# Edge-loop semaphore handshakes: counts started one ahead on five engine-to-engine semaphore groups, and a new semaphore for handing the row buffers back to ScalarE

A Trainium2 kernel in raw Bass, reviewed for correctness before it was run.

## The reference

~~~python
import numpy as np
import jax
import jax.numpy as jnp
def _softmax(x, axis=-1):
    return jax.nn.softmax(x, axis=axis)
def _gelu(x):
    return jax.nn.gelu(x, approximate=True)
def _silu(x):
    return jax.nn.silu(x)
def _sigmoid(x):
    return jax.nn.sigmoid(x)
def _layernorm(x, axis=-1, eps=1e-05):
    m = jnp.mean(x, axis=axis, keepdims=True)
    v = jnp.var(x, axis=axis, keepdims=True)
    return (x - m) / jnp.sqrt(v + eps)
def _scatter_add(tgt, idx, src, axis=0):
    return tgt.at[idx].add(src)
def _segment_sum(src, seg, n):
    return jax.ops.segment_sum(src, seg, n)
kernel_name = 'mk_gnn_ffn_d1_gnn_r8_a0ba56'
def setup_inputs(seed: int=0):
    np.random.seed(seed)
    _w = jnp.asarray
    def _rec_inputs():
        import jax
        import jax.numpy as jnp
        _gk = jax.random.key(seed)
        x = -6.415e-05 + 1 * jax.random.normal(jax.random.fold_in(_gk, 1), (1250, 512), jnp.float32)
        _s = jax.random.randint(jax.random.fold_in(_gk, 2), (10000,), 0, 1250, jnp.int32)
        _d = jax.random.randint(jax.random.fold_in(_gk, 3), (10000,), 0, 1250, jnp.int32)
        _loop = jnp.arange(1250, dtype=jnp.int32)
        src = jnp.concatenate([_s, _d, _loop])
        dst = jnp.concatenate([_d, _s, _loop])
        _o = jnp.argsort(dst, stable=True)
        src = src[_o]
        dst = dst[_o]
        edge_attr_512 = -8.16379e-05 + 0.999858 * jax.random.normal(jax.random.fold_in(_gk, 12), (21250, 512), jnp.float32)
        return (x, src, dst, edge_attr_512)
    x, src, dst, edge_attr_512 = _rec_inputs()
    def _L0_gnn_setup():
        import jax, jax.numpy as jnp
        import numpy as np
        N_NODES = 2500
        N_EDGES = 25000
        N_SEG = 16
        EXTENT = 32
        N_PATHS = 64
        OP_SIZE = N_SEG * EXTENT
        key = jax.random.key(seed)
        k1, k2, k3, k4, k5, k6 = jax.random.split(key, 6)
        x_nodes = jax.random.normal(k1, (N_NODES, OP_SIZE), dtype=jnp.float32)
        x_edges = jax.random.normal(k2, (N_EDGES, OP_SIZE), dtype=jnp.float32)
        path_coeffs = jax.random.normal(k3, (N_PATHS,), dtype=jnp.float32)
        src = jax.random.randint(k4, (N_EDGES,), 0, N_NODES, dtype=jnp.int64)
        dst = jax.random.randint(k5, (N_EDGES,), 0, N_NODES, dtype=jnp.int64)
        path_indices = jax.random.randint(k6, (N_PATHS, 3), 0, N_SEG, dtype=jnp.int64)
        return {'x_nodes': x_nodes, 'x_edges': x_edges, 'path_coeffs': path_coeffs, 'src': src, 'dst': dst, 'path_indices': path_indices}
    _L0_gnn_all = _L0_gnn_setup()
    _L0_gnn_in = {k: v for k, v in _L0_gnn_all.items() if k in ('path_coeffs', 'path_indices')}
    del _L0_gnn_all
    def _L0_ffn_setup():
        import jax, jax.numpy as jnp
        import numpy as np
        FP8_MAX = 448.0
        K, N = (512, 512)
        key = jax.random.key(seed)
        kx, kw = jax.random.split(key)
        x = jax.random.normal(kx, (8, 1024, K), dtype=jnp.float32)
        weight = jax.random.normal(kw, (K, N), dtype=jnp.float32) * 0.02
        return {'x': x, 'weight': weight}
    _L0_ffn_all = _L0_ffn_setup()
    _L0_ffn_in = {k: v for k, v in _L0_ffn_all.items() if k in ('weight',)}
    del _L0_ffn_all
    return {'x': x, 'src': src, 'dst': dst, 'edge_attr_512': edge_attr_512, 'L0_gnn_path_coeffs': _L0_gnn_in['path_coeffs'], 'L0_gnn_path_indices': _L0_gnn_in['path_indices'], 'L0_ffn_weight': _L0_ffn_in['weight']}
def reference(x, src, dst, edge_attr_512, L0_gnn_path_coeffs, L0_gnn_path_indices, L0_ffn_weight):
    import jax
    import jax.numpy as jnp
    def _L0_gnn_ref(x_nodes, x_edges, path_coeffs, src, dst, path_indices):
        import jax, jax.numpy as jnp
        import numpy as np
        N_NODES = 2500
        N_EDGES = 25000
        N_SEG = 16
        EXTENT = 32
        N_PATHS = 64
        OP_SIZE = N_SEG * EXTENT
        n_nodes = x_nodes.shape[0]
        x1 = x_nodes[src].reshape(-1, N_SEG, EXTENT)
        x2 = x_edges.reshape(-1, N_SEG, EXTENT)
        i1, i2, i3 = (path_indices[:, 0], path_indices[:, 1], path_indices[:, 2])
        contrib = path_coeffs[None, :, None] * x1[:, i1, :] * x2[:, i2, :]
        edge_out = jnp.zeros((x2.shape[0], N_SEG, EXTENT), x_nodes.dtype).at[:, i3, :].add(contrib)
        out = jnp.zeros((n_nodes, OP_SIZE), x_nodes.dtype).at[dst].add(edge_out.reshape(-1, OP_SIZE))
        return out
    def _L0_ffn_ref(x, weight):
        import jax, jax.numpy as jnp
        import numpy as np
        FP8_MAX = 448.0
        K, N = (512, 512)
        B, S, _ = x.shape
        x2d = x.reshape(-1, K)
        x_amax = jnp.max(jnp.abs(x2d))
        x_scale = FP8_MAX / jnp.maximum(x_amax, 1e-12)
        x_fp8 = jnp.clip(x2d * x_scale, -FP8_MAX, FP8_MAX).astype(jnp.float8_e4m3fn)
        w_amax = jnp.max(jnp.abs(weight))
        w_scale = FP8_MAX / jnp.maximum(w_amax, 1e-12)
        w_fp8 = jnp.clip(weight.T * w_scale, -FP8_MAX, FP8_MAX).astype(jnp.float8_e4m3fn)
        res = jnp.matmul(x_fp8.astype(jnp.float32), w_fp8.astype(jnp.float32).T)
        out = res * (1.0 / x_scale * (1.0 / w_scale))
        return out.reshape(B, S, N).astype(x.dtype)
    x = x + _L0_gnn_ref(_layernorm(x, axis=-1), edge_attr_512, L0_gnn_path_coeffs, src, dst, L0_gnn_path_indices)
    x = x + _L0_ffn_ref(_layernorm(x, axis=-1)[None], L0_ffn_weight)[0]
    return x
_drawn_inputs = setup_inputs
def setup_inputs(seed=0):
    import zlib
    import numpy as np
    out = dict(_drawn_inputs(seed))
    spreads = {}
    factors = {}
    for name, (base, spread) in spreads.items():
        noise = np.random.default_rng([zlib.crc32(name.encode()), seed]).standard_normal(out[name].shape)
        drawn = base * np.exp(spread * noise) if base else spread * noise
        out[name] = jnp.asarray(drawn.astype(out[name].dtype))
    for name, factor in factors.items():
        out[name] = (out[name] * factor).astype(out[name].dtype)
    return out
~~~

## The kernel before

This version passed the check below.

~~~python
import concourse.bass as bass
from concourse import mybir
from concourse.alu_op_type import AluOpType as ALU
from contextlib import ExitStack
NODES, EDGES, DIM, PATHS = 1250, 21250, 512, 64
SEGS, EXT = 16, 32
P = 128
QUARTERS, EIGHTH = 4, 8
QCOLS = SEGS * EIGHTH
WIN = 32
WIN_TILES, GROUP_TILES = 3, 12
GROUP_WINS = GROUP_TILES // WIN_TILES
FULL_TILES = EDGES // P
TAIL = EDGES - FULL_TILES * P
GROUPS = -(-(FULL_TILES + 1) // GROUP_TILES)
TILES = GROUPS * GROUP_TILES
WINS = TILES // WIN_TILES
PAIRS = GROUPS // 2
MAIN_TILES = 10
CHUNK = 16
CHUNKS = PATHS // CHUNK
BODY_CHUNKS = 2 * CHUNKS
GEN_PASSES = -(-NODES // WIN)
TABLE_ROWS = NODES + WIN
NT = 10
LAST = NODES - (NT - 1) * P
FP8_MAX = 448.0
F32_ROUND = 1.5 * 2.0 ** 20
def gnn_ffn(nc, x, x_quarters, edges, src_t, dst_t, paths, i3_rep, coef_rep, weight_q,
            ident_c, cols_c, elem_c, out):
    fp32, bf16, i32 = mybir.dt.float32, mybir.dt.bfloat16, mybir.dt.int32
    ACT = mybir.ActivationFunctionType
    AX = mybir.AxisListType.X
    ctx = ExitStack()
    with ctx:
        def sb(name, shape, dt=fp32):
            return ctx.enter_context(nc.sbuf_tensor(name, shape, dt))
        def pb(name, shape, dt=fp32):
            return ctx.enter_context(nc.psum_tensor(name, shape, dt))
        def sem(name):
            return ctx.enter_context(nc.semaphore(name))
        xn_dram = nc.dram_tensor("xn_dram", [NODES, DIM], fp32, kind="Internal").ap()
        table = nc.dram_tensor("sum_table", [QUARTERS, TABLE_ROWS, QCOLS], fp32, kind="Internal").ap()
        x1 = [sb(f"x1_{b}", [P, GROUP_TILES, DIM]) for b in range(2)]
        x2 = [sb(f"x2_{b}", [P, GROUP_TILES, DIM]) for b in range(2)]
        prod = [sb(f"prod_{s}", [P, GROUP_TILES, CHUNK, EXT]) for s in range(2)]
        onehot = [sb(f"onehot_{b}", [P, GROUP_TILES, WIN]) for b in range(2)]
        src_slot = [sb(f"src_slot_{b}", [P, GROUP_TILES], i32) for b in range(2)]
        sums = [sb(f"sums_{s}", [P, GROUP_WINS, CHUNK * EIGHTH]) for s in range(2)]
        sums_T = [sb(f"sums_T_{s}", [P, GROUP_WINS, P]) for s in range(2)]
        rows = [sb(f"rows_{b}", [P, GROUP_WINS, QCOLS]) for b in range(2)]
        src_sb = sb("src_sb", [P, TILES], i32)
        dst_sb = sb("dst_sb", [P, TILES], i32)
        dst_f = sb("dst_f", [P, TILES])
        rel_near = sb("rel_near", [P, TILES])
        rel_far = sb("rel_far", [P, TILES])
        outside = sb("outside", [P, TILES])
        above = sb("above", [P, TILES])
        outside_n = sb("outside_n", [P, 1])
        far_flag = sb("far_flag", [1, 1], i32)
        row_near = sb("row_near", [1, WINS], i32)
        row_far_f = sb("row_far_f", [1, WINS])
        row_far = sb("row_far", [1, WINS], i32)
        paths_sb = sb("paths_sb", [1, PATHS, 3], i32)
        off_a = sb("off_a", [1, PATHS])
        packed_f = sb("packed_f", [1, PATHS])
        packed = sb("packed", [1, PATHS], i32)
        i3_sb = sb("i3_sb", [P, CHUNKS], i32)
        coef_sb = sb("coef_sb", [P, CHUNKS])
        i3_col = sb("i3_col", [P, CHUNKS])
        combine = sb("combine", [P, CHUNKS, QCOLS])
        ident = sb("ident", [P, P])
        ident_b = sb("ident_b", [P, P], bf16)
        cols = sb("cols", [P, P])
        elem = sb("elem", [P, 2])
        ones = sb("ones", [P, P])
        zeros = sb("zeros", [P, QCOLS])
        stats = sb("stats", [P, NT, 6])
        mv = sb("mv", [P, NT, 2])
        var_e = sb("var_e", [P, NT])
        std = sb("std", [P, NT])
        inv = sb("inv", [P, NT])
        quot = sb("quot", [P, NT])
        rstd = sb("rstd", [P, NT])
        wq = sb("wq", [P, QUARTERS, DIM], bf16)
        mx = sb("mx", [P, 2])
        mx_all = sb("mx_all", [1, 2])
        mx_bc = sb("mx_bc", [P, 2])
        mx_inv = sb("mx_inv", [P, 2])
        scale = sb("scale", [P, 2])
        scale_inv = sb("scale_inv", [P, 2])
        out_scale = sb("out_scale", [P, 1])
        nodes0 = prod[0][:, :, :, :].rearrange("p t q e -> p (t q e)")[:, 0:NT * DIM]\
            .rearrange("p (t c) -> p t c", c=DIM)
        normed0 = prod[1][:, :, :, :].rearrange("p t q e -> p (t q e)")[:, 0:NT * DIM]\
            .rearrange("p (t c) -> p t c", c=DIM)
        w_sb, w_tmp, w_exp = (sb(name, [P, QUARTERS, DIM])[:, :, :] for name in ("w_sb", "w_tmp", "w_exp"))
        nodes1 = x1[0][:, 0:NT, :]
        y = x2[0][:, 0:NT, :]
        tmp = x2[1][:, 0:NT, :]
        yq = prod[0][:, :, :, :].rearrange("p t q e -> p (t q e)")[:, 0:NT * DIM // 2]\
            .bitcast(bf16).rearrange("p (t c) -> p t c", c=DIM)
        yqT = prod[0][:, :, :, :].rearrange("p t q e -> p (t q e)")[:, NT * DIM // 2:NT * DIM]\
            .bitcast(bf16).rearrange("p (t k c) -> p t k c", k=4, c=P)
        res = normed0
        acc = [pb(f"acc_{s}", [P, GROUP_WINS, CHUNK * EIGHTH]) for s in range(2)]
        turn = [pb(f"turn_{s}", [P, GROUP_WINS, P]) for s in range(2)]
        comb = [pb(f"comb_{b}", [P, GROUP_WINS, QCOLS]) for b in range(2)]
        small = pb("small", [P, 512])
        turn_b = [turn[s][:, :, :].rearrange("p w c -> p (w c)")[:, 0:2 * P].bitcast(bf16)
                  .rearrange("p (q c) -> p q c", q=QUARTERS) for s in range(2)]
        s_const = sem("s_const")
        s_nodes = sem("s_nodes")
        s_idx = sem("s_idx")
        s_weight = sem("s_weight")
        s_init = sem("s_init")
        s_dve = sem("s_dve")
        s_var = sem("s_var")
        s_std = sem("s_std")
        s_normed = sem("s_normed")
        s_normed_out = sem("s_normed_out")
        s_dstf = sem("s_dstf")
        s_base = sem("s_base")
        s_outside = sem("s_outside")
        s_outside_sum = sem("s_outside_sum")
        s_ready = sem("s_ready")
        s_combine = sem("s_combine")
        s_table_init = sem("s_table_init")
        s_zero = sem("s_zero")
        s_x1 = [sem(f"s_x1_{b}") for b in range(2)]
        s_x2 = [sem(f"s_x2_{b}") for b in range(2)]
        s_src = sem("s_src")
        s_onehot = [sem(f"s_onehot_{b}") for b in range(2)]
        s_prod = [sem(f"s_prod_{s}") for s in range(2)]
        s_scattered = [sem(f"s_scattered_{s}") for s in range(2)]
        s_sums = [sem(f"s_sums_{s}") for s in range(2)]
        s_turned = [sem(f"s_turned_{s}") for s in range(2)]
        s_sums_T = [sem(f"s_sums_T_{s}") for s in range(2)]
        s_combined = [sem(f"s_combined_{b}") for b in range(2)]
        s_rows = [sem(f"s_rows_{b}") for b in range(2)]
        s_added = [sem(f"s_added_{b}") for b in range(2)]
        s_far = sem("s_far")
        s_waited_pool = sem("s_waited_pool")
        s_waited_dve = sem("s_waited_dve")
        s_table_done = sem("s_table_done")
        s_pass = sem("s_pass")
        s_back = sem("s_back")
        s_zrow = sem("s_zrow")
        s_wmax = sem("s_wmax")
        s_mxT = sem("s_mxT")
        s_mx1 = sem("s_mx1")
        s_mxb = sem("s_mxb")
        s_idb = sem("s_idb")
        s_yq = sem("s_yq")
        s_yT = sem("s_yT")
        s_yTc = sem("s_yTc")
        s_mm = sem("s_mm")
        s_res = sem("s_res")
        s_out = sem("s_out")
        block = ctx.enter_context(nc.Block())
        def branch_on(eng, near, far):
            flag = eng.alloc_register("flag")
            eng.load(flag, far_flag[0:1, 0:1])
            with eng.If_eq(flag, 0):
                near()
            with eng.Else():
                with eng.Fori(0, GEN_PASSES) as p:
                    far(p)
            eng.nop()
        @block.sync
        def _(sp):
            sp.dma_start(nodes0[:, 0:NT - 1, :],
                         x[0:(NT - 1) * P, :].rearrange("(t p) c -> p t c", p=P)).then_inc(s_nodes, 16)
            sp.wait_ge(s_zrow, 1)
            sp.dma_start(nodes0[0:LAST, NT - 1, :], x[(NT - 1) * P:NODES, :]).then_inc(s_nodes, 16)
            sp.dma_start(table[:, 0:NODES, :], x_quarters).then_inc(s_table_init, 16)
            sp.wait_ge(s_zero, 1)
            for q in range(QUARTERS):
                sp.dma_start(table[q, NODES:TABLE_ROWS, :], zeros[0:WIN, :]).then_inc(s_table_init, 16)
            def load(g, b, tail=False):
                row = g * (GROUP_TILES * P)
                sp.dma_start(x2[b][:, 0:MAIN_TILES, :],
                             edges[bass.ds(row, MAIN_TILES * P), :].rearrange("(t p) c -> p t c", p=P))\
                    .then_inc(s_x2[b], 16)
                if not tail:
                    sp.dma_start(x2[b][:, MAIN_TILES:GROUP_TILES, :],
                                 edges[bass.ds(row + MAIN_TILES * P, 2 * P), :]
                                 .rearrange("(t p) c -> p t c", p=P)).then_inc(s_x2[b], 16)
                else:
                    sp.dma_start(x2[b][:, MAIN_TILES:GROUP_TILES, :],
                                 edges[EDGES - P:EDGES, :].rearrange("(o p) c -> p o c", o=1)
                                 .broadcast_to((P, 2, DIM))).then_inc(s_x2[b], 16)
            def edge_pass(n):
                sp.wait_ge(s_prod[1], n * (PAIRS * BODY_CHUNKS // 2))
                for b in range(2):
                    load(b, b)
                def step(it):
                    for b in range(2):
                        sp.wait_ge(s_prod[1], (n * PAIRS + it) * CHUNKS + (2 * b - 2))
                        load(2 * it + b, b)
                with sp.Fori(1, PAIRS - 1) as it:
                    step(it)
                for b in range(2):
                    sp.wait_ge(s_prod[1], (n * PAIRS + PAIRS - 1) * CHUNKS + (2 * b - 2))
                    load(GROUPS - 2 + b, b, tail=(b == 1))
            sp.wait_ge(s_ready, 1)
            branch_on(sp, lambda: edge_pass(0), edge_pass)
            sp.wait_ge(s_table_done, 1)
            for q in range(QUARTERS):
                sp.dma_start(nodes1[:, 0:NT - 1, q * QCOLS:(q + 1) * QCOLS],
                             table[q, 0:(NT - 1) * P, :].rearrange("(t p) c -> p t c", p=P)).then_inc(s_back, 16)
            sp.wait_ge(s_zrow, 2)
            for q in range(QUARTERS):
                sp.dma_start(nodes1[0:LAST, NT - 1, q * QCOLS:(q + 1) * QCOLS],
                             table[q, (NT - 1) * P:NODES, :]).then_inc(s_back, 16)
            for t in range(NT):
                sp.wait_ge(s_res, t + 1)
                n = P if t < NT - 1 else LAST
                sp.dma_start(out[t * P:t * P + n, :], res[0:n, t, :]).then_inc(s_out, 16)
            sp.wait_ge(s_out, 16 * NT)
        @block.gpsimd
        def _(pool):
            def take_wait():
                pool.sem_inc(s_waited_pool, 1)
            def indices(g, b):
                nc.gpsimd.tensor_copy(src_slot[b][:, :], src_sb[:, bass.ds(g * GROUP_TILES, GROUP_TILES)])\
                    .then_inc(s_src, 1)
            def gather(n, it, b):
                pool.wait_ge(s_src, (n * PAIRS + it) * 2 + (b + 1))
                take_wait()
                for t in range(GROUP_TILES):
                    nc.gpsimd.indirect_dma_start(
                        out=x1[b][:, t, :], out_offset=None, in_=xn_dram,
                        in_offset=bass.IndirectOffsetOnAxis(ap=src_slot[b][:, t:t + 1], axis=0))\
                        .then_inc(s_x1[b], 16)
            def add_rows(n, it, b, row_of, regs):
                pool.load(regs, row_of[0:1, bass.ds((2 * it + b) * GROUP_WINS, GROUP_WINS)])
                k = n * PAIRS + it
                pool.wait_ge(s_rows[b], k + 1)
                for w in range(GROUP_WINS):
                    row = pool.snap(regs[w], min_val=0, max_val=TABLE_ROWS - WIN)
                    pool.dma_start(table[:, bass.ds(row, WIN), :], rows[b][:, w, :], accum_op=ALU.add)\
                        .then_inc(s_added[b], 16)
                    pool.wait_ge(s_added[b], k * (16 * GROUP_WINS) + 16 * (w + 1))
                    take_wait()
            def edge_pass(n, row_of, regs):
                for b in range(2):
                    indices(b, b)
                    gather(n, 0, b)
                with pool.Fori(1, PAIRS) as it:
                    for b in range(2):
                        k = n * PAIRS + it
                        pool.wait_ge(s_prod[1], k * CHUNKS + (2 * b - 2))
                        take_wait()
                        indices(2 * it + b, b)
                        gather(n, it, b)
                        add_rows(n, it - 1, b, row_of, regs)
                for b in range(2):
                    add_rows(n, PAIRS - 1, b, row_of, regs)
            nc.gpsimd.memset(zeros[:, :], 0.0).then_inc(s_zero, 1)
            nc.gpsimd.memset(row_far_f[:, :], 0.0).then_inc(s_far, 1)
            pool.wait_ge(s_far, 1)
            nc.gpsimd.tensor_copy(row_far[:, :], row_far_f[:, :]).then_inc(s_far, 1)
            pool.wait_ge(s_idx, 16 * 2)
            pool.wait_ge(s_const, 16 * 3)
            pool.wait_ge(s_ready, 1)
            pool.wait_ge(s_far, 2)
            pool.wait_ge(s_normed_out, 16 * 2)
            pool.wait_ge(s_table_init, 16 * (1 + QUARTERS))
            regs = [pool.alloc_register(f"row_{w}") for w in range(GROUP_WINS)]
            def near():
                edge_pass(0, row_near, regs)
            def far(p):
                edge_pass(p, row_far, regs)
                nc.gpsimd.tensor_scalar(rel_far[:, :], rel_far[:, :], float(-WIN), None, ALU.add).then_inc(s_far, 1)
                nc.gpsimd.tensor_scalar(row_far_f[:, :], row_far_f[:, :], float(WIN), None, ALU.add)\
                    .then_inc(s_far, 1)
                pool.wait_ge(s_far, p * 3 + 4)
                take_wait()
                nc.gpsimd.tensor_copy(row_far[:, :], row_far_f[:, :]).then_inc(s_far, 1)
                pool.wait_ge(s_far, p * 3 + 5)
            branch_on(pool, near, far)
            pool.nop().then_inc(s_table_done, 1)
        @block.vector
        def _(dve):
            chain = [0]
            def link(ins):
                chain[0] += 1
                ins.then_inc(s_dve, 1)
                dve.wait_ge(s_dve, chain[0])
            def layer_stats(nodes, t):
                link(nc.vector.bn_stats(stats[:, t, :], nodes[:, t, :]))
                nc.vector.bn_aggr(mv[:, t, :], stats[:, t, :]).then_inc(s_dve, 1)
                chain[0] += 1
            def rstd_of(k):
                dve.wait_ge(s_dve, chain[0])
                nc.vector.tensor_scalar(var_e[:, :], mv[:, :, 1], 1e-5, None, ALU.add).then_inc(s_var, 1)
                dve.wait_ge(s_std, k)
                link(nc.vector.reciprocal(inv[:, :], std[:, :]))
                link(nc.vector.tensor_tensor(quot[:, :], var_e[:, :], inv[:, :], ALU.mult))
                link(nc.vector.tensor_tensor(quot[:, :], quot[:, :], std[:, :], ALU.add))
                link(nc.vector.tensor_scalar(quot[:, :], quot[:, :], 0.5, None, ALU.mult))
                link(nc.vector.reciprocal(rstd[:, :], quot[:, :]))
            def fp8_scale(k):
                link(nc.vector.tensor_scalar(mx_bc[:, k:k + 1], small[:, k:k + 1], 1e-12, None, ALU.max))
                link(nc.vector.reciprocal(mx_inv[:, k:k + 1], mx_bc[:, k:k + 1]))
                link(nc.vector.tensor_scalar(scale[:, k:k + 1], mx_inv[:, k:k + 1], FP8_MAX, None, ALU.mult))
                link(nc.vector.reciprocal(scale_inv[:, k:k + 1], scale[:, k:k + 1]))
            def to_fp8(src, t1, t2, dst, k):
                link(nc.vector.tensor_scalar(t1, src, scale[:, k:k + 1], FP8_MAX, ALU.mult, ALU.min))
                link(nc.vector.tensor_scalar(t1, t1, -FP8_MAX, None, ALU.max))
                link(nc.vector.tensor_scalar(t2.bitcast(i32), t1.bitcast(i32), 0x7F800000, None, ALU.bitwise_and))
                link(nc.vector.tensor_scalar(t2, t2, 2.0 ** -6, F32_ROUND, ALU.max, ALU.mult))
                link(nc.vector.tensor_tensor(t1, t1, t2, ALU.add))
                return nc.vector.tensor_tensor(dst, t1, t2, ALU.subtract)
            nc.vector.memset(nodes0[96:P, NT - 1, :], 0.0).then_inc(s_zrow, 1)
            link(nc.vector.memset(ones[:, :], 1.0))
            dve.wait_ge(s_idx, 16 * 2)
            nc.vector.tensor_copy(dst_f[:, :], dst_sb[:, :]).then_inc(s_dstf, 1)
            dve.wait_ge(s_nodes, 32)
            for t in range(NT):
                layer_stats(nodes0, t)
            rstd_of(1)
            for t in range(NT):
                last = nc.vector.tensor_scalar(normed0[:, t, :], nodes0[:, t, :], mv[:, t, 0:1], rstd[:, t:t + 1],
                                               ALU.subtract, ALU.mult)
            last.then_inc(s_normed, 1)
            dve.wait_ge(s_const, 16 * 3)
            dve.wait_ge(s_base, 1)
            link(nc.vector.tensor_tensor(rel_near[:, :].rearrange("p (w t) -> p w t", t=WIN_TILES),
                                         dst_f[:, :].rearrange("p (w t) -> p w t", t=WIN_TILES),
                                         small[:, 0:WINS].rearrange("p (w o) -> p w o", o=1)
                                         .broadcast_to((P, WINS, WIN_TILES)), ALU.subtract))
            link(nc.vector.tensor_copy(row_near[:, :], small[0:1, 0:WINS]))
            link(nc.vector.tensor_scalar(outside[:, :], rel_near[:, :], 0.0, None, ALU.is_lt))
            link(nc.vector.tensor_scalar(above[:, :], rel_near[:, :], float(WIN - 1), None, ALU.is_gt))
            link(nc.vector.tensor_tensor(outside[:, :], outside[:, :], above[:, :], ALU.add))
            nc.vector.reduce_sum(outside_n[:, :], outside[:, :], AX).then_inc(s_outside, 1)
            dve.wait_ge(s_outside, 1)
            for rel in (rel_near, rel_far):
                if rel is rel_far:
                    link(nc.vector.tensor_copy(rel_far[:, :], dst_f[:, :]))
                link(nc.vector.memset(rel[0:P, FULL_TILES + 1:TILES], -1e5))
                link(nc.vector.tensor_tensor(rel[:, FULL_TILES:FULL_TILES + 1], rel[:, FULL_TILES:FULL_TILES + 1],
                                             elem[:, 1:2], ALU.add))
            dve.wait_ge(s_idx, 16 * 5)
            link(nc.vector.tensor_scalar(off_a[:, :], paths_sb[:, :, 0], float(EXT), None, ALU.mult))
            link(nc.vector.tensor_scalar(packed_f[:, :], paths_sb[:, :, 1], float(EXT * 65536), None, ALU.mult))
            link(nc.vector.tensor_tensor(packed_f[:, :], packed_f[:, :], off_a[:, :], ALU.add))
            link(nc.vector.tensor_copy(packed[:, :], packed_f[:, :]))
            link(nc.vector.tensor_scalar(i3_col[:, :], i3_sb[:, :], float(EIGHTH), elem[:, 0:1], ALU.mult, ALU.add))
            for c in range(CHUNKS):
                last = nc.vector.tensor_scalar(combine[:, c, :], cols[:, :], i3_col[:, c:c + 1], coef_sb[:, c:c + 1],
                                               ALU.is_equal, ALU.mult)
            last.then_inc(s_combine, 1)
            dve.wait_ge(s_outside_sum, 1)
            link(nc.vector.tensor_copy(far_flag[:, :], small[0:1, 64:65]))
            nc.vector.tensor_copy(ident_b[:, :], ident[:, :]).then_inc(s_ready, 1)
            dve.wait_ge(s_weight, 16)
            nc.vector.tensor_reduce(mx[:, 1:2], w_sb.rearrange("p a b -> p (a b)"), AX, ALU.max,
                                    apply_absolute_value=True).then_inc(s_wmax, 1)
            dve.wait_ge(s_mxT, 1)
            nc.vector.reduce_max(mx_all[:, 1:2], small[0:1, 128:256], AX).then_inc(s_mx1, 1)
            dve.wait_ge(s_mxb, 1)
            fp8_scale(1)
            link(to_fp8(w_sb, w_tmp, w_exp, wq[:, :, :], 1))
            nc.vector.engine_nop().then_inc(s_wmax, 1)
            regs = [dve.alloc_register(f"path_{p}") for p in range(PATHS // 2)]
            ra, rb = dve.alloc_register("off_a"), dve.alloc_register("off_b")
            def windows(rel, g, b):
                nc.vector.tensor_tensor(
                    onehot[b][:, :, :],
                    rel[:, bass.ds(g * GROUP_TILES, GROUP_TILES)].rearrange("p (t o) -> p t o", o=1)
                    .broadcast_to((P, GROUP_TILES, WIN)),
                    cols[:, 0:WIN].rearrange("p (o n) -> p o n", o=1).broadcast_to((P, GROUP_TILES, WIN)),
                    ALU.is_equal).then_inc(s_onehot[b], 1)
            def load_paths(c):
                for h in range(2):
                    dve.load(regs[16 * h:16 * h + 16], packed[0:1, c * CHUNK + 16 * h:c * CHUNK + 16 * h + 16])
            def edge_pass(n, rel):
                with dve.Fori(0, PAIRS) as it:
                    k = n * PAIRS + it
                    for b in range(2):
                        load_paths(0)
                        dve.wait_ge(s_x1[b], k * (16 * GROUP_TILES) + 16 * GROUP_TILES)
                        dve.wait_ge(s_x2[b], k * 32 + 32)
                        for c in range(CHUNKS):
                            s = c % 2
                            dve.wait_ge(s_scattered[s], k * CHUNKS + (2 * b + c // 2))
                            if c == 0:
                                windows(rel, 2 * it + b, b)
                            for q in range(CHUNK):
                                r = regs[(c % 2) * CHUNK + q]
                                dve.reg_alu(ra, r, 0xFFFF, ALU.bitwise_and)
                                dve.reg_alu(rb, r, 16, ALU.logical_shift_right)
                                a = dve.snap(ra, min_val=0, max_val=DIM - EXT)
                                bb = dve.snap(rb, min_val=0, max_val=DIM - EXT)
                                last = nc.vector.tensor_tensor(prod[s][:, :, q, :], x1[b][:, :, bass.ds(a, EXT)],
                                                               x2[b][:, :, bass.ds(bb, EXT)], ALU.mult)
                            last.then_inc(s_prod[s], 1)
                            if c == 1:
                                load_paths(2)
            def far(p):
                dve.wait_ge(s_far, p * 3 + 2)
                dve.sem_inc(s_waited_dve, 1)
                edge_pass(p, rel_far)
            branch_on(dve, lambda: edge_pass(0, rel_near), far)
            nc.vector.memset(nodes1[96:P, NT - 1, :], 0.0).then_inc(s_zrow, 1)
            dve.wait_ge(s_back, 16 * 2 * QUARTERS)
            for t in range(NT):
                layer_stats(nodes1, t)
            rstd_of(2)
            for t in range(NT):
                link(nc.vector.tensor_scalar(y[:, t, :], nodes1[:, t, :], mv[:, t, 0:1], rstd[:, t:t + 1],
                                             ALU.subtract, ALU.mult))
            nc.vector.tensor_reduce(mx[:, 0:1], y.rearrange("p a b -> p (a b)"), AX, ALU.max,
                                    apply_absolute_value=True).then_inc(s_wmax, 1)
            dve.wait_ge(s_mxT, 2)
            nc.vector.reduce_max(mx_all[:, 0:1], small[0:1, 128:256], AX).then_inc(s_mx1, 1)
            dve.wait_ge(s_mxb, 2)
            fp8_scale(0)
            link(nc.vector.tensor_tensor(out_scale[:, :], scale_inv[:, 0:1], scale_inv[:, 1:2], ALU.mult))
            for t in range(NT):
                to_fp8(y[:, t, :], y[:, t, :], tmp[:, t, :], yq[:, t, :], 0).then_inc(s_yq, 1)
            for t in range(NT):
                dve.wait_ge(s_mm, t + 1)
                nc.vector.scalar_tensor_tensor(
                    out=res[:, t, :], in0=comb[t % 2][:, :, :].rearrange("p a b -> p (a b)"),
                    scalar=out_scale[:, 0:1], in1=nodes1[:, t, :],
                    op0=ALU.mult, op1=ALU.add).then_inc(s_res, 1)
        @block.scalar
        def _(act):
            act.dma_start(src_sb[:, :], src_t).then_inc(s_idx, 16)
            act.dma_start(dst_sb[:, :], dst_t).then_inc(s_idx, 16)
            act.dma_start(ident[:, :], ident_c).then_inc(s_const, 16)
            act.dma_start(cols[:, :], cols_c).then_inc(s_const, 16)
            act.dma_start(elem[:, :], elem_c).then_inc(s_const, 16)
            act.wait_ge(s_idx, 32)
            act.dma_start(paths_sb[:, :, :], paths.rearrange("(o p) k -> o p k", o=1)).then_inc(s_idx, 16)
            act.dma_start(i3_sb[:, :], i3_rep).then_inc(s_idx, 16)
            act.dma_start(coef_sb[:, :], coef_rep).then_inc(s_idx, 16)
            act.dma_start(w_sb, weight_q.rearrange("q k n -> k q n")).then_inc(s_weight, 16)
            act.wait_ge(s_var, 1)
            nc.scalar.activation(std[:, :], var_e[:, :], ACT.Sqrt).then_inc(s_std, 1)
            act.wait_ge(s_normed, 1)
            act.dma_start(xn_dram[0:(NT - 1) * P, :].rearrange("(t p) c -> p t c", p=P),
                          normed0[:, 0:NT - 1, :]).then_inc(s_normed_out, 16)
            act.dma_start(xn_dram[(NT - 1) * P:NODES, :], normed0[0:LAST, NT - 1, :]).then_inc(s_normed_out, 16)
            act.wait_ge(s_ready, 1)
            def edge_pass(n):
                with act.Fori(0, PAIRS) as it:
                    k = n * PAIRS + it
                    for c in range(BODY_CHUNKS + 1):
                        s = c % 2
                        if c >= 1:
                            act.wait_ge(s_turned[1 - s], k * CHUNKS + ((c - 1) // 2 + 1))
                            nc.scalar.activation(sums_T[1 - s][:, :, :], turn[1 - s][:, :, :], ACT.Copy)\
                                .then_inc(s_sums_T[1 - s], 1)
                        if c < BODY_CHUNKS:
                            act.wait_ge(s_scattered[s], k * CHUNKS + (c // 2 + 1))
                            nc.scalar.activation(sums[s][:, :, :], acc[s][:, :, :], ACT.Copy).then_inc(s_sums[s], 1)
                        if c in (CHUNKS, 2 * CHUNKS):
                            b = c // CHUNKS - 1
                            act.wait_ge(s_combined[b], k + 1)
                            act.wait_ge(s_added[b], k * (16 * GROUP_WINS))
                            nc.scalar.activation(rows[b][:, :, :], comb[b][:, :, :], ACT.Copy).then_inc(s_rows[b], 1)
            branch_on(act, lambda: edge_pass(0), edge_pass)
            act.wait_ge(s_var, 2)
            nc.scalar.activation(std[:, :], var_e[:, :], ACT.Sqrt).then_inc(s_std, 1)
            for t in range(NT):
                act.wait_ge(s_yT, t + 1)
                nc.scalar.activation(yqT[:, t, :, :], turn_b[t % 2], ACT.Copy).then_inc(s_yTc, 1)
        @block.tensor
        def _(pe):
            pe.wait_ge(s_dstf, 1)
            nc.tensor.matmul(small[:, 0:WINS], ones[0:1, :], dst_f[0:1, 0:TILES:WIN_TILES], start=True, stop=True)\
                .then_inc(s_base, 1)
            pe.wait_ge(s_outside, 1)
            nc.tensor.matmul(small[0:1, 64:65], outside_n[:, :], ones[:, 0:1], start=True, stop=True)\
                .then_inc(s_outside_sum, 1)
            pe.wait_ge(s_const, 16 * 3)
            def spread_max(k, n):
                pe.wait_ge(s_wmax, n)
                nc.tensor.transpose(small[0:1, 128:256], mx[:, k:k + 1], ident[:, :]).then_inc(s_mxT, 1)
                pe.wait_ge(s_mx1, 2 - k)
                nc.tensor.matmul(small[:, k:k + 1], ones[0:1, :], mx_all[0:1, k:k + 1], start=True, stop=True)\
                    .then_inc(s_mxb, 1)
            pe.wait_ge(s_ready, 1)
            spread_max(1, 1)
            pe.wait_ge(s_combine, 1)
            def scatter(k, b, c):
                s = c % 2
                if c == 0:
                    pe.wait_ge(s_onehot[b], k + 1)
                pe.wait_ge(s_prod[s], k * CHUNKS + (2 * b + c // 2 + 1))
                pe.wait_ge(s_sums[s], k * CHUNKS + (2 * b + c // 2))
                for t in range(GROUP_TILES):
                    for q in range(QUARTERS):
                        last = nc.tensor.matmul(acc[s][32 * q:32 * q + 32, t // WIN_TILES, :], onehot[b][:, t, :],
                                                prod[s][:, t, :, EIGHTH * q:EIGHTH * q + EIGHTH],
                                                start=(t == 0), stop=(t == GROUP_TILES - 1),
                                                skip_group_check=True)
                last.then_inc(s_scattered[s], 1)
            def turn_chunk(k, c):
                s = c % 2
                pe.wait_ge(s_sums[s], k * CHUNKS + (c // 2 + 1))
                pe.wait_ge(s_sums_T[s], k * CHUNKS + c // 2)
                for w in range(GROUP_WINS):
                    last = nc.tensor.transpose(turn[s][:, w, :], sums[s][:, w, :], ident[:, :])
                last.then_inc(s_turned[s], 1)
            def combine_chunk(k, c):
                s, b, cc = c % 2, c // CHUNKS, c % CHUNKS
                pe.wait_ge(s_sums_T[s], k * CHUNKS + (c // 2 + 1))
                if cc == 0:
                    pe.wait_ge(s_rows[b], k)
                for w in range(GROUP_WINS):
                    last = nc.tensor.matmul(comb[b][:, w, :], sums_T[s][:, w, :], combine[:, cc, :],
                                            start=(cc == 0 and w == 0), stop=(cc == CHUNKS - 1),
                                            skip_group_check=True)
                if cc == CHUNKS - 1:
                    last.then_inc(s_combined[b], 1)
            def edge_pass(n):
                with pe.Fori(0, PAIRS) as it:
                    k = n * PAIRS + it
                    for c in range(BODY_CHUNKS + 1):
                        if c >= 1:
                            turn_chunk(k, c - 1)
                        if c < BODY_CHUNKS:
                            scatter(k, c // CHUNKS, c % CHUNKS)
                        if c >= 1:
                            combine_chunk(k, c - 1)
            branch_on(pe, lambda: edge_pass(0), edge_pass)
            spread_max(0, 3)
            for t in range(NT + 1):
                if t < NT:
                    pe.wait_ge(s_yq, t + 1)
                    if t >= 2:
                        pe.wait_ge(s_yTc, t - 1)
                    for q in range(QUARTERS):
                        last = nc.tensor.transpose(turn_b[t % 2][:, q, :], yq[:, t, q * P:(q + 1) * P], ident_b[:, :])
                    last.then_inc(s_yT, 1)
                if t >= 1:
                    pe.wait_ge(s_yTc, t)
                    if t >= 3:
                        pe.wait_ge(s_res, t - 2)
                    for q in range(QUARTERS):
                        last = nc.tensor.matmul(comb[(t - 1) % 2][:, :, :], yqT[:, t - 1, q, :], wq[:, q, :],
                                                start=(q == 0), stop=(q == QUARTERS - 1))
                    last.then_inc(s_mm, 1)
def kernel(x, src, dst, edge_attr_512, L0_gnn_path_coeffs, L0_gnn_path_indices, L0_ffn_weight):
    import numpy as np
    import concourse.bacc as bacc
    from concourse.bass_utils import run_bass_kernel_spmd
    x, src, dst, edges, coef, paths, weight = (np.asarray(a) for a in (
        x, src, dst, edge_attr_512, L0_gnn_path_coeffs, L0_gnn_path_indices, L0_ffn_weight))
    order = np.concatenate([np.arange(FULL_TILES * P)] + [np.arange(EDGES - P, EDGES)] * 2)
    elem = np.stack([np.arange(P) % EIGHTH, np.where(np.arange(P) < P - TAIL, -1e5, 0.0)], 1)
    arrays = {
        "x": x,
        "x_quarters": x.reshape(NODES, SEGS, QUARTERS, EIGHTH).transpose(2, 0, 1, 3).reshape(QUARTERS, NODES, QCOLS),
        "edges": edges,
        "src_t": src[order].reshape(TILES, P).T,
        "dst_t": dst[order].reshape(TILES, P).T,
        "paths": paths,
        "i3_rep": np.repeat(paths[:, 2].reshape(CHUNKS, CHUNK), EIGHTH, 1).T,
        "coef_rep": np.repeat(coef.reshape(CHUNKS, CHUNK), EIGHTH, 1).T,
        "weight_q": weight.reshape(SEGS, QUARTERS, EIGHTH, SEGS, QUARTERS, EIGHTH).transpose(1, 0, 2, 4, 3, 5)
        .reshape(QUARTERS, P, DIM),
        "ident_c": np.eye(P, dtype=np.float32),
        "cols_c": np.tile(np.arange(P, dtype=np.float32), (P, 1)),
        "elem_c": elem.astype(np.float32),
    }
    nc = bacc.Bacc("TRN2", target_bir_lowering=False, num_devices=1)
    arrays = {k: np.ascontiguousarray(a) for k, a in arrays.items()}
    aps = {k: nc.dram_tensor(k, a.shape, mybir.dt.from_np(a.dtype), kind="ExternalInput").ap()
           for k, a in arrays.items()}
    out = nc.dram_tensor("out", (NODES, DIM), mybir.dt.float32, kind="ExternalOutput").ap()
    gnn_ffn(nc, **aps, out=out)
    r = run_bass_kernel_spmd(nc, [arrays], core_ids=[0])
    return np.ascontiguousarray(r.results[0]["out"].reshape(NODES, QUARTERS, SEGS, EIGHTH).transpose(0, 2, 1, 3)
                                .reshape(NODES, DIM))
~~~

## The change

The edge loop's buffer-free waits used to start at a target of zero, so a first-trip wait was met by a semaphore that nothing had raised. The new version raises `s_prod`, `s_scattered`, `s_sums`, `s_sums_T` and `s_rows` by `AHEAD` on the engine that owns each one, and adds `AHEAD` to the waits on them. ScalarE's direct wait on the DMA semaphore `s_added` becomes a wait on `s_rows_free`, which GpSimd raises once a window group's accumulating DMAs have landed. Data flow, tiling and arithmetic stay as they were.

~~~diff
--- before.py
+++ after.py
@@ -19,8 +19,9 @@
 MAIN_TILES = 10
 CHUNK = 16
 CHUNKS = PATHS // CHUNK
 BODY_CHUNKS = 2 * CHUNKS
+AHEAD = 1
 GEN_PASSES = -(-NODES // WIN)
 TABLE_ROWS = NODES + WIN
 NT = 10
 LAST = NODES - (NT - 1) * P
@@ -138,8 +139,9 @@
         s_sums_T = [sem(f"s_sums_T_{s}") for s in range(2)]
         s_combined = [sem(f"s_combined_{b}") for b in range(2)]
         s_rows = [sem(f"s_rows_{b}") for b in range(2)]
         s_added = [sem(f"s_added_{b}") for b in range(2)]
+        s_rows_free = [sem(f"s_rows_free_{b}") for b in range(2)]
         s_far = sem("s_far")
         s_waited_pool = sem("s_waited_pool")
         s_waited_dve = sem("s_waited_dve")
         s_table_done = sem("s_table_done")
@@ -190,19 +192,19 @@
                     sp.dma_start(x2[b][:, MAIN_TILES:GROUP_TILES, :],
                                  edges[EDGES - P:EDGES, :].rearrange("(o p) c -> p o c", o=1)
                                  .broadcast_to((P, 2, DIM))).then_inc(s_x2[b], 16)
             def edge_pass(n):
-                sp.wait_ge(s_prod[1], n * (PAIRS * BODY_CHUNKS // 2))
+                sp.wait_ge(s_prod[1], n * (PAIRS * CHUNKS) + AHEAD)
                 for b in range(2):
                     load(b, b)
                 def step(it):
                     for b in range(2):
-                        sp.wait_ge(s_prod[1], (n * PAIRS + it) * CHUNKS + (2 * b - 2))
+                        sp.wait_ge(s_prod[1], AHEAD + (n * PAIRS + it) * CHUNKS + (2 * b - 2))
                         load(2 * it + b, b)
                 with sp.Fori(1, PAIRS - 1) as it:
                     step(it)
                 for b in range(2):
-                    sp.wait_ge(s_prod[1], (n * PAIRS + PAIRS - 1) * CHUNKS + (2 * b - 2))
+                    sp.wait_ge(s_prod[1], AHEAD + (n * PAIRS + PAIRS - 1) * CHUNKS + (2 * b - 2))
                     load(GROUPS - 2 + b, b, tail=(b == 1))
             sp.wait_ge(s_ready, 1)
             branch_on(sp, lambda: edge_pass(0), edge_pass)
             sp.wait_ge(s_table_done, 1)
@@ -235,29 +237,33 @@
                         .then_inc(s_x1[b], 16)
             def add_rows(n, it, b, row_of, regs):
                 pool.load(regs, row_of[0:1, bass.ds((2 * it + b) * GROUP_WINS, GROUP_WINS)])
                 k = n * PAIRS + it
-                pool.wait_ge(s_rows[b], k + 1)
+                pool.wait_ge(s_rows[b], AHEAD + k + 1)
                 for w in range(GROUP_WINS):
                     row = pool.snap(regs[w], min_val=0, max_val=TABLE_ROWS - WIN)
                     pool.dma_start(table[:, bass.ds(row, WIN), :], rows[b][:, w, :], accum_op=ALU.add)\
                         .then_inc(s_added[b], 16)
                     pool.wait_ge(s_added[b], k * (16 * GROUP_WINS) + 16 * (w + 1))
-                    take_wait()
+                    if w < GROUP_WINS - 1:
+                        take_wait()
+                pool.sem_inc(s_rows_free[b], 1)
             def edge_pass(n, row_of, regs):
                 for b in range(2):
                     indices(b, b)
                     gather(n, 0, b)
                 with pool.Fori(1, PAIRS) as it:
                     for b in range(2):
                         k = n * PAIRS + it
-                        pool.wait_ge(s_prod[1], k * CHUNKS + (2 * b - 2))
+                        pool.wait_ge(s_prod[1], AHEAD + k * CHUNKS + (2 * b - 2))
                         take_wait()
                         indices(2 * it + b, b)
                         gather(n, it, b)
                         add_rows(n, it - 1, b, row_of, regs)
                 for b in range(2):
                     add_rows(n, PAIRS - 1, b, row_of, regs)
+            for b in range(2):
+                pool.sem_inc(s_rows_free[b], AHEAD)
             nc.gpsimd.memset(zeros[:, :], 0.0).then_inc(s_zero, 1)
             nc.gpsimd.memset(row_far_f[:, :], 0.0).then_inc(s_far, 1)
             pool.wait_ge(s_far, 1)
             nc.gpsimd.tensor_copy(row_far[:, :], row_far_f[:, :]).then_inc(s_far, 1)
@@ -312,8 +318,10 @@
                 link(nc.vector.tensor_scalar(t2.bitcast(i32), t1.bitcast(i32), 0x7F800000, None, ALU.bitwise_and))
                 link(nc.vector.tensor_scalar(t2, t2, 2.0 ** -6, F32_ROUND, ALU.max, ALU.mult))
                 link(nc.vector.tensor_tensor(t1, t1, t2, ALU.add))
                 return nc.vector.tensor_tensor(dst, t1, t2, ALU.subtract)
+            for s in range(2):
+                dve.sem_inc(s_prod[s], AHEAD)
             nc.vector.memset(nodes0[96:P, NT - 1, :], 0.0).then_inc(s_zrow, 1)
             link(nc.vector.memset(ones[:, :], 1.0))
             dve.wait_ge(s_idx, 16 * 2)
             nc.vector.tensor_copy(dst_f[:, :], dst_sb[:, :]).then_inc(s_dstf, 1)
@@ -385,9 +393,9 @@
                         dve.wait_ge(s_x1[b], k * (16 * GROUP_TILES) + 16 * GROUP_TILES)
                         dve.wait_ge(s_x2[b], k * 32 + 32)
                         for c in range(CHUNKS):
                             s = c % 2
-                            dve.wait_ge(s_scattered[s], k * CHUNKS + (2 * b + c // 2))
+                            dve.wait_ge(s_scattered[s], AHEAD + k * CHUNKS + (2 * b + c // 2))
                             if c == 0:
                                 windows(rel, 2 * it + b, b)
                             for q in range(CHUNK):
                                 r = regs[(c % 2) * CHUNK + q]
@@ -446,8 +454,10 @@
             act.dma_start(xn_dram[0:(NT - 1) * P, :].rearrange("(t p) c -> p t c", p=P),
                           normed0[:, 0:NT - 1, :]).then_inc(s_normed_out, 16)
             act.dma_start(xn_dram[(NT - 1) * P:NODES, :], normed0[0:LAST, NT - 1, :]).then_inc(s_normed_out, 16)
             act.wait_ge(s_ready, 1)
+            for ahead in (*s_sums, *s_sums_T, *s_rows):
+                act.sem_inc(ahead, AHEAD)
             def edge_pass(n):
                 with act.Fori(0, PAIRS) as it:
                     k = n * PAIRS + it
                     for c in range(BODY_CHUNKS + 1):
@@ -456,14 +466,14 @@
                             act.wait_ge(s_turned[1 - s], k * CHUNKS + ((c - 1) // 2 + 1))
                             nc.scalar.activation(sums_T[1 - s][:, :, :], turn[1 - s][:, :, :], ACT.Copy)\
                                 .then_inc(s_sums_T[1 - s], 1)
                         if c < BODY_CHUNKS:
-                            act.wait_ge(s_scattered[s], k * CHUNKS + (c // 2 + 1))
+                            act.wait_ge(s_scattered[s], AHEAD + k * CHUNKS + (c // 2 + 1))
                             nc.scalar.activation(sums[s][:, :, :], acc[s][:, :, :], ACT.Copy).then_inc(s_sums[s], 1)
                         if c in (CHUNKS, 2 * CHUNKS):
                             b = c // CHUNKS - 1
                             act.wait_ge(s_combined[b], k + 1)
-                            act.wait_ge(s_added[b], k * (16 * GROUP_WINS))
+                            act.wait_ge(s_rows_free[b], AHEAD + k)
                             nc.scalar.activation(rows[b][:, :, :], comb[b][:, :, :], ACT.Copy).then_inc(s_rows[b], 1)
             branch_on(act, lambda: edge_pass(0), edge_pass)
             act.wait_ge(s_var, 2)
             nc.scalar.activation(std[:, :], var_e[:, :], ACT.Sqrt).then_inc(s_std, 1)
@@ -471,8 +481,10 @@
                 act.wait_ge(s_yT, t + 1)
                 nc.scalar.activation(yqT[:, t, :, :], turn_b[t % 2], ACT.Copy).then_inc(s_yTc, 1)
         @block.tensor
         def _(pe):
+            for s in range(2):
+                pe.sem_inc(s_scattered[s], AHEAD)
             pe.wait_ge(s_dstf, 1)
             nc.tensor.matmul(small[:, 0:WINS], ones[0:1, :], dst_f[0:1, 0:TILES:WIN_TILES], start=True, stop=True)\
                 .then_inc(s_base, 1)
             pe.wait_ge(s_outside, 1)
@@ -491,10 +503,10 @@
             def scatter(k, b, c):
                 s = c % 2
                 if c == 0:
                     pe.wait_ge(s_onehot[b], k + 1)
-                pe.wait_ge(s_prod[s], k * CHUNKS + (2 * b + c // 2 + 1))
-                pe.wait_ge(s_sums[s], k * CHUNKS + (2 * b + c // 2))
+                pe.wait_ge(s_prod[s], AHEAD + k * CHUNKS + (2 * b + c // 2 + 1))
+                pe.wait_ge(s_sums[s], AHEAD + k * CHUNKS + (2 * b + c // 2))
                 for t in range(GROUP_TILES):
                     for q in range(QUARTERS):
                         last = nc.tensor.matmul(acc[s][32 * q:32 * q + 32, t // WIN_TILES, :], onehot[b][:, t, :],
                                                 prod[s][:, t, :, EIGHTH * q:EIGHTH * q + EIGHTH],
@@ -502,18 +514,18 @@
                                                 skip_group_check=True)
                 last.then_inc(s_scattered[s], 1)
             def turn_chunk(k, c):
                 s = c % 2
-                pe.wait_ge(s_sums[s], k * CHUNKS + (c // 2 + 1))
-                pe.wait_ge(s_sums_T[s], k * CHUNKS + c // 2)
+                pe.wait_ge(s_sums[s], AHEAD + k * CHUNKS + (c // 2 + 1))
+                pe.wait_ge(s_sums_T[s], AHEAD + k * CHUNKS + c // 2)
                 for w in range(GROUP_WINS):
                     last = nc.tensor.transpose(turn[s][:, w, :], sums[s][:, w, :], ident[:, :])
                 last.then_inc(s_turned[s], 1)
             def combine_chunk(k, c):
                 s, b, cc = c % 2, c // CHUNKS, c % CHUNKS
-                pe.wait_ge(s_sums_T[s], k * CHUNKS + (c // 2 + 1))
+                pe.wait_ge(s_sums_T[s], AHEAD + k * CHUNKS + (c // 2 + 1))
                 if cc == 0:
-                    pe.wait_ge(s_rows[b], k)
+                    pe.wait_ge(s_rows[b], AHEAD + k)
                 for w in range(GROUP_WINS):
                     last = nc.tensor.matmul(comb[b][:, w, :], sums_T[s][:, w, :], combine[:, cc, :],
                                             start=(cc == 0 and w == 0), stop=(cc == CHUNKS - 1),
                                             skip_group_check=True)
~~~

## The check

The check is the build for the chip, then a run in the instruction-level simulator with its race detector on. The run must end, and the outputs must be finite and agree with the reference within bounds. The ways it can end:

A. it passes
B. a data race: two accesses to the same memory (SBUF, PSUM or DRAM) that nothing orders, a PSUM bank conflict among them
C. a semaphore race: a wait that different increments can meet, or an increment or clear that is not ordered with a wait and can change what the wait sees
D. deadlock or hang: instructions wait on each other for ever, whether the build finds the cycle, the simulator stops, or the run times out
E. NaN or inf turns up in an output or on the way
F. wrong values: finite, but they differ from the reference by more than the check allows
G. a read of memory that was never written or still holds another tile's data, or an access out of bounds
H. the build refuses the kernel: no space, an operand or instruction that the hardware rules do not allow, or a check of the builder such as low-precision accumulation
I. the chip stops the program with an error

## The review, before the run

Constants: PAIRS = 7, CHUNKS = 4, BODY_CHUNKS = 8, GROUP_WINS = 4. The real danger is a shifted semaphore with one wait left unshifted, so each one is traced below.

**`s_prod[s]`.** DVE raises both by 1 as its first instructions. The `last.then_inc(s_prod[s], 1)` increments follow on the same engine, 4 per pair for each s.
- SP's pass-start wait is `n * (PAIRS * CHUNKS) + AHEAD`. The old `PAIRS * BODY_CHUNKS // 2` is also 28 per pass.
- Before refilling slot b in pair k, DVE must have finished group (k-1, b), which is 4(k-1) + 2(b+1) = 4k + 2b - 2 increments. SP's `step`, SP's tail and the GpSimd gather all wait for that plus 1.
- `scatter` waits for 1 + 4k + 2b + c//2 + 1. No other wait on `s_prod` exists.

**`s_scattered[s]`.** PE raises it first, then on the last matmul of each chunk. DVE waits for 1 + 4k + 2b + c//2, meaning all earlier uses of `prod[s]` are consumed. ACT waits for 1 + 4k + c//2 + 1. Both are shifted.

**`s_sums`, `s_sums_T`.** ACT raises them after `s_ready`, before its loop.
- The `acc` reuse wait in `scatter`, both waits in `turn_chunk` and the first wait in `combine_chunk` are all shifted.
- PE now needs ACT's increment before its first scatter. ACT reaches it without needing any edge-loop result, so no cycle forms.

**`s_rows[b]`.** ACT adds 1 per pair. PE's reuse of `comb[b]` waits for 1 + k, and GpSimd's `add_rows` waits for 1 + k + 1. Both are shifted.

**Semaphores left alone.** `s_onehot`, `s_turned`, `s_combined`, `s_src`, `s_x1` and `s_x2` keep their old counts and their old waits. The smallest target among those waits is already positive.

**`s_rows_free[b]`** is the only new semaphore pair and the place that deserves the least trust.
- ACT overwrites `rows[b]` in pair k after `act.wait_ge(s_rows_free[b], AHEAD + k)`. GpSimd starts it at 1 and adds 1 per `add_rows`, so value 1 + k means `add_rows(k-1, b)` is over.
- In `add_rows`, every DMA is followed by a wait on `s_added[b]`. The last reaches k·64 + 64, so all four DMA reads of `rows[b]` have landed.
- The increment is a sequencer operation, but so is the wait before it. The chain DMA, GpSimd wait, `sem_inc`, ACT wait is therefore complete.
- The dropped fourth `take_wait()` is replaced by this `sem_inc`, which directly follows the same wait. Nothing waits on `s_waited_pool`, so its lower count does not matter.
- GpSimd's next increment needs `s_rows[b]` from ACT's next write, so the two sides alternate. The last value is 8 and ACT's last target is 7.

**Semaphore-race shape.** Each pre-increment comes from the same engine as the later increments and precedes them in its stream. No wait can be met by increments from two unordered sources. DMA semaphores receive no odd increments, since `s_added` stays in steps of 16.

**Deadlock.** GpSimd still issues `gather(n, it, b)` before `add_rows(n, it - 1, b)`. ACT's wait for pair k needs rows already produced in pair k-1, as before. The start-up increments on DVE, PE and GpSimd have no waits in front of them.

**General branch.** Counts run on through n·PAIRS in every wait, and the start-up increments lie outside the pass loop, so they occur once.

**Build.** `sem_inc` was already used on two engines. `AHEAD + expr` needs only the reflected add that `n * PAIRS + it` already used. Two more semaphores stay below the 256 on the core, of which some are reserved. Shifted offsets may add one cached wait value on ACT or DVE, a small register concern.

**Memory and numerics.** Tiles, PSUM banks, matmul flags, DMA shapes and fp8 arithmetic are untouched. PSUM reuse of `acc`, `turn` and `comb` keeps its ordering under the shifted counts.

Chances: A 90%, B 2%, C 3%, D 2%, E 0.5%, F 0.5%, G 0.5%, H 1%, I 0.5%.

Forecast: A

## The result

The version passed the check.

## Which parts matter

Each of these was run through the same check:

- the change without its part at lines 199 to 239 (from `sp.wait_ge(s_prod[1], (n * PAIRS + it) * CHUNKS + (2 * b - 2))`) of the kernel before: failed with a data race ("RaceCondition: Single-core race (core 0) / WRITE(x2_0) without proper synchronization with prior op READ(x2_0) which is DVE instruction #112, but this WRITE is only synchronized with DVE instructions through #107. The current op is SDMA packets on HWDGE queue of SP (qSPDynamicHW) engines 0,1,2,3,4,5,6,7,8,9,10,11,12,13,14,15 (#11 on engine 0). / Prior Instruction I-1766 : DVE TensorTensor out=[dt.float32@prod_0_set+128:[[6144, 128], [512, 12], [1, 32]]] in=[dt.float32@x1_0_set:R[DVE_tmp_1769][[6144, 128], [512, 12], [1, 32]], dt.float32@x2_0_set:R[DVE_tm")
- the change without its part at lines 245 to 260 (from `take_wait()`) of the kernel before: failed with a data race ("RaceCondition: Single-core race (core 0) / WRITE(x1_0) without proper synchronization with prior op READ(x1_0) which is DVE instruction #115, but this WRITE is only synchronized with DVE instructions through #107. The current op is SDMA packets on SWDGE queue 0 (qPoolDynamic) engines 0,1,2,3,4,5,6,7,8,9,10,11,12,13,14,15 (#24 on engine 0). / Prior Instruction I-1813 : DVE TensorTensor out=[dt.float32@prod_0_set+224:[[6144, 128], [512, 12], [1, 32]]] in=[dt.float32@x1_0_set:R[DVE_tmp_1816][[6144, 128], [512, 12], [1, 32]], dt.float32@x2_0_set:R[DVE_tmp_18")
- the change without its part at lines 495 to 515 (from `pe.wait_ge(s_prod[s], k * CHUNKS + (2 * b + c // 2 + 1))`) of the kernel before: read memory that it had not written, or went out of bounds ("RuntimeError: Attempt to read data for sbuf tensor prod_0 (id: 10) accessed memory that's partially uninitialized")

## Why

The change raises five semaphore groups by `AHEAD` and moves their waits by the same amount. It holds because no wait on a raised semaphore keeps its old target. Three runs with a part left out show what an unmoved wait does.

**Refill of `x2`.** SP may overwrite slot 0 only when DVE has finished all four chunks of its group. At `it` = 1, `b` = 0 the line `sp.wait_ge(s_prod[1], AHEAD + (n * PAIRS + it) * CHUNKS + (2 * b - 2))` asks for 3 in the near branch. That is the head start plus the increments of chunks 1 and 3.

With the old target of 2, the head start plus chunk 1 is enough. The first run shows this as a race on `x2_0`. DVE issues 74 instructions before its loop, `windows` is the 75th, chunk 0 is 76 to 91 and chunk 1 is 92 to 107. The message says the write is synchronised "through #107", the last product of chunk 1 in the first trip. Its reader, #112, is the fifth product of chunk 2, which matches `prod_0_set+128`.

**Refill of `x1`.** The gather is guarded by `pool.wait_ge(s_prod[1], AHEAD + k * CHUNKS + (2 * b - 2))`. Without that part the same #107 appears. The reader is #115, the eighth product of chunk 2, at offset +224.

**PE's reads of `prod`.** The first scatter needs `AHEAD + k * CHUNKS + (2 * b + c // 2 + 1)` = 2. The old target, 1, is met by the head start alone. The third run reports `prod_0` as "partially uninitialized". This fits the code: `nodes0` fills only `NT * DIM` = 5120 of the 6144 columns, so tiles 10 and 11 are unwritten before the loop. Which matmul made the read is not shown.

**Reuse of `rows[b]`.** ACT waits `act.wait_ge(s_rows_free[b], AHEAD + k)`. Value 1 + k means `add_rows` of pair k-1 has passed its last wait on `s_added[b]`, at (k-1)·64 + 64. All four DMA reads of `rows[b]` have then landed. GpSimd's increment follows that wait in its own stream, so the order from DMA to ACT is complete. In the near branch the final count is 8 and ACT's last target is 7. An increment placed before the final wait would leave the last DMA unordered (not run).

**No start-up cycle.** The head starts on DVE, PE and GpSimd have no wait before them. ACT's follow `act.wait_ge(s_ready, 1)`, which needs nothing from the edge loop.

**Not settled.** Each run removed several lines at once. The first also restored the old `s_rows` target, and the third restored all the PE targets. The second also dropped both increments of `s_rows_free`, which by reading would leave ACT waiting for ever; the race came first. So no run isolates `s_rows_free`, DVE's wait on `s_scattered`, ACT's waits, or a missing head start. No tool message shown says which branch ran, so the counts for n > 0 in the general branch rest on reading. The version before also passed, so no run shows what the head start gains.

## On a chip

No chip run is shown, so real timing and the branch not taken are left open. The Trainium skill's "PSUM — Partial Sum Buffer" says that an increment on a sequencer-only instruction does not signal that earlier engine work has completed. By the code, the `sem_inc` on `s_rows_free` is safe under that rule because it follows a wait on the DMA semaphore itself.

## The review in hindsight

The forecast was right. The deciding step was to name the danger as "a shifted semaphore with one wait left unshifted" and then list every wait on each raised semaphore. The runs bear this out for `s_prod[1]` on both SP and GpSimd: old targets there gave races on `x2_0` and `x1_0`. Old targets on PE gave the unwritten read of `prod_0`.

The formula "4(k-1) + 2(b+1) = 4k + 2b - 2 increments" is the count whose loss by one the first two messages show. At k = 1, b = 0 it needs two real increments, and an unmoved wait accepts one.

The review called `s_rows_free` the place deserving least trust and closed it with the final `s_added` wait and the counts 8 and 7. The pass agrees, though no run isolates that handshake. The remark that shifted offsets might add a cached wait value was not tied to any line; it carried only a small part of the doubt.

## What to carry to other kernels

When a semaphore gets a head start, list every wait on it on every engine and check that each target moved by the same amount. One unmoved wait is met an increment early, which showed up here as a buffer refilled while still being read, or a buffer read before it was written. When a completion is passed on by a sequencer-side increment, check that a wait that covers the real completion, or an explicit drain where it is the engine's own compute, stands before it in the same stream.
